# A change to a kernel

A Trainium2 kernel in raw Bass. Each change is traced through the code before it is run; then its result is given, and at the end why.

## The inputs

From the reference program:

~~~python
kernel_name = 'mk_decoder_postln_d1_seqx_r8_d62d4e'
~~~

The reference program's inputs, by name, type and shape:

~~~text
x: float32 [64, 128, 128]
ctx_768: float32 [64, 77, 96]
L0_attn_attention_mask: float32 [4, 128]
L0_attn_rel_embeddings: float32 [64, 128]
L0_attn_Wq: float32 [128, 128]
L0_attn_bq: float32 [128]
L0_attn_Wk: float32 [128, 128]
L0_attn_bk: float32 [128]
L0_attn_Wv: float32 [128, 128]
L0_attn_bv: float32 [128]
L0_attn_Wo: float32 [128, 128]
L0_attn_bo: float32 [128]
L0_attn_ln_scale: float32 [128]
L0_attn_ln_bias: float32 [128]
L0_xattn_W_d2v: float32 [128, 96]
L0_xattn_b_d2v: float32 [128]
L0_xattn_W_img: float32 [128, 128]
L0_xattn_b_img: float32 [128]
L0_xattn_W_txt: float32 [128, 128]
L0_xattn_b_txt: float32 [128]
L0_xattn_W_att0: float32 [64, 128]
L0_xattn_b_att0: float32 [64]
L0_xattn_W_att1: float32 [64, 128]
L0_xattn_b_att1: float32 [64]
L0_xattn_W_f1: float32 [512, 256]
L0_xattn_b_f1: float32 [512]
L0_xattn_W_f2: float32 [128, 512]
L0_xattn_b_f2: float32 [128]
L0_ffn_Wg: float32 [4, 128, 4]
L0_ffn_bg: float32 [4, 4]
L0_ffn_W1: float32 [4, 128, 512]
L0_ffn_b1: float32 [4, 512]
L0_ffn_W2: float32 [4, 512, 128]
L0_ffn_b2: float32 [4, 128]
~~~

## The kernel

This version passes the check below. Parts that the changes do not touch are left out, as marked.

~~~python
import math
from contextlib import ExitStack
import numpy as np
import concourse.bass as bass
from concourse import mybir
F32 = mybir.dt.float32
F16 = mybir.dt.float16
BF16 = mybir.dt.bfloat16
ALU = mybir.AluOpType
ACT = mybir.ActivationFunctionType
AX_X = mybir.AxisListType.X
AX_XY = mybir.AxisListType.XY
RMAX = bass.bass_isa.ReduceOp.max
P = 128
B, S, H = 64, 128, 128
NB = 4
NBLK = B // NB
TOK = NB * S
# ... lines 19 to 30 left out
class Count:
    def __init__(self, sem, per, credit=0):
        self.sem, self.per, self.credit = sem, per, credit
    def at(self, i, n):
        return i * self.per + (n + self.credit)
# ... lines 36 to 46 left out
    out, at = [], 0
# ... lines 48 to 52 left out
        at = end
    return out
def hold(eng, spare, sem, value):
    eng.wait_ge(sem, value)
    eng.sem_inc(spare, 1)
# ... lines 58 to 62 left out
def attention_stage(nc, held, dr, X):
    with ExitStack() as ctx:
        def sb(name, shape, dt=F32):
            return ctx.enter_context(nc.sbuf_tensor("a_" + name, shape, dt))
        def bank(name, dt=F32):
            return ctx.enter_context(nc.psum_tensor("a_" + name, [P, 512], dt))
        def sem(name):
            return held.enter_context(nc.semaphore("a_" + name))
        Wq, Wk, Wv, Wo = (sb(n, [P, H]) for n in ("Wq", "Wk", "Wv", "Wo"))
        bq, bk = sb("bq", [P, 1]), sb("bk", [P, 1])
        bv_all, bo_all, scale_all, bias_all = (sb(n, [P, H]) for n in ("bv_all", "bo_all", "scale_all", "bias_all"))
        keys = sb("keys", [P, 2, 2, WIN], F16)
        ident = sb("ident", [P, P])
# ... lines 76 to 78 left out
        qT = kT = sb("qkT", [P, NB, S])
# ... lines 80 to 87 left out
        T = sb("T", [P, 2, HG, S])
# ... lines 89 to 93 left out
        mx, nm = (sb(n, [P, 2, HG]) for n in ("mx", "nm"))
# ... lines 95 to 97 left out
        R = sb("R", [P, NB, H])
# ... lines 99 to 110 left out
        xb, xT_ps, xT_ok, q_ps, k_ps, v_ps, v_ok, mq, mk, qs_ok = (
            Count(sem(n), 1) for n in
            ("xb", "xT_ps", "xT_ok", "q_ps", "k_ps", "v_ps", "v_ok", "mq", "mk", "qs_ok"))
        q_ok, k_ok = Count(sem("q_ok"), 2), Count(sem("k_ok"), 2)
# ... lines 115 to 118 left out
        s_ps = Count(sem("s_ps"), UNITS)
        t_ok = Count(sem("t_ok"), UNITS, credit=2)
        max_ok = Count(sem("max_ok"), UNITS)
        nm_ok = Count(sem("nm_ok"), UNITS)
        e_ok = Count(sem("e_ok"), UNITS, credit=2)
# ... lines 124 to 132 left out
        r_ok = Count(sem("r_ok"), 1, credit=1)
# ... lines 134 to 136 left out
        spare_pool, spare_dve = sem("spare_pool"), sem("spare_dve")
        block = ctx.enter_context(nc.Block())
# ... lines 139 to 326 left out
        def act_projections(act, i, nxt, which):
            src, dst, halves, bias, done = {"x": (xT_ps, xT, None, 0.0, xT_ok), "q": (q_ps, qT, qH, bq[:, :], q_ok),
# ... lines 329 to 348 left out
        def spread_rows(act, i, nxt, c):
# ... lines 350 to 352 left out
            dst, r0 = (C2P, c * RPC) if c < CHUNKS else (P2C, (c - CHUNKS) * RPC)
# ... lines 354 to 357 left out
        def _(act):
# ... lines 359 to 366 left out
            with act.Fori(0, NBLK) as i:
                for u in range(UNITS + 7):
# ... lines 369 to 375 left out
                    if u < UNITS:
                        act.wait_ge(nm_ok.sem, nm_ok.at(i, u + 1))
                        act.wait_ge(et_ps.sem, et_ps.at(i, u - 2))
                        for h in range(HG):
                            last = act.activation(E[:, u % 3, h, :], T[:, u % 2, h, :], ACT.Exp,
                                                  bias=nm[:, u % 2, h:h + 1], scale=ATT_SCALE)
# ... lines 382 to 500 left out
CTX, DIN = 77, 96
CB4 = NB * CTX
# ... lines 503 to 505 left out
OC = FFN // P
EMB_SCALE = 1.0 / math.sqrt(H)
QUANT = ("d2v", "img", "txt", "att0", "att1", "f1", "f2")
def cross_attention_stage(nc, held, dr, X, CUR):
    used = []
    with ExitStack() as ctx:
        def sb(name, shape, dt=F32):
            return ctx.enter_context(nc.sbuf_tensor("b_" + name, shape, dt))
        def bank(name, dt=F32):
            return ctx.enter_context(nc.psum_tensor("b_" + name, [P, 2048 // mybir.dt.size(dt)], dt))
        def sem(name):
            used.append(ctx.enter_context(nc.semaphore("b_" + name)))
            return used[-1]
        VIS = sb("VIS", [P, B, CTX])
        IMG = sb("IMG", [P, B, CTX])
        KT = [VIS, sb("KT1", [P, B, CTX])]
        shape = {"d2v": (P, 1, DIN), "img": (P, 1, H), "txt": (P, 1, H), "att0": (H // 2, 1, H),
# ... lines 523 to 532 left out
        Wn, Wt, Wb = views(VIS, F32), views(IMG, F32), views(KT[1], BF16)
        QT = {"d2v": sb("QTd2v", [P, 1, P], BF16), "img": sb("QTimg", [P, 1, P], BF16),
              "txt": sb("QTtxt", [P, 1, P], BF16), "att0": sb("QTatt0", [P, 1, P], BF16),
              "att1": sb("QTatt1", [P, 1, P], BF16), "f1": sb("QTf1", [P, 2, FFN], BF16),
              "f2": sb("QTf2", [P, OC, P], BF16)}
        col = {n: sb("c" + n, [P, 1]) for n in ("d2v", "img", "txt", "att0", "att1")}
        bf1 = sb("bf1", [P, OC])
        att_all = sb("att_all", [P, 2, H // 2])
        bf2_all = sb("bf2_all", [P, H])
        wsum = sb("wsum", [P, 7])
        wscale, whalf, wneg = (sb(n, [P, 7]) for n in ("wscale", "whalf", "wneg"))
        ones = sb("ones", [P, P])
        identb = sb("identb", [P, P], BF16)
        ident = sb("ident", [P, P])
        QN = ("ctx", "vis", "img", "x", "cat", "h")
        am, gm, qs, qi = (sb(n, [P, 6]) for n in ("am", "gm", "qs", "qi"))
        sc = sb("sc", [P, 7])
        C = CUR[:, 0:B * DIN].rearrange("p (b d) -> p b d", b=B)
        KV = [sb(f"KV{l}", [P, B, H // 2]) for l in range(2)]
# ... lines 552 to 573 stand in the diff
        half = sb("half", [P, NB])
        loaded, consts = sem("loaded"), sem("consts")
        step = sem("step")
        spare_pool, spare_dve, spare_act = sem("spare_pool"), sem("spare_dve"), sem("spare_act")
        bk = [bank(f"b{n}") for n in range(8)]
        loads = []
        for n in QUANT:
            src = dr["W_" + n]
            loads.append((src.rearrange("(c p) k -> p c k", p=min(P, src.shape[0])), Wn[n][:, :, :]))
        for n in col:
            if n in ("att0", "att1"):
                half_col = dr["b_" + n].rearrange("(p a) -> p a", a=1)
                loads += [(half_col, col[n][0:H // 2, :]), (half_col, col[n][H // 2:H, :])]
            else:
                loads.append((dr["b_" + n].rearrange("(p a) -> p a", a=1), col[n][:, :]))
        loads.append((dr["b_f1"].rearrange("(c p) -> p c", p=P), bf1[:, :]))
        for l in range(2):
            loads.append((dr[f"b_att{l}"].rearrange("(a n) -> a n", a=1).to_broadcast([P, H // 2]), att_all[:, l, :]))
        loads.append((dr["b_f2"].rearrange("(a n) -> a n", a=1).to_broadcast([P, H]), bf2_all[:, :]))
        loads.append((dr["ctx_768"].rearrange("b p d -> p b d"), C[0:CTX, :, :]))
        LOADS = 16 * len(loads)
        with nc.Block() as block:
# ... lines 596 to 599 left out
            def _(sp):
                with nc.allow_non_contiguous_dma(reason="bias columns, once"):
                    for src, dst in loads:
                        sp.dma_start(dst, src).then_inc(loaded, 16)
            @block.gpsimd
            def _(pool):
                identity(pool, ident[:, :], P, consts, 0)
                pool.memset(ones[:, :], 1.0).then_inc(consts, 1)
                pool.memset(half[:, :], -0.5).then_inc(consts, 1)
                pool.wait_ge(consts, 4)
                pool.tensor_copy(identb[:, :], ident[:, :]).then_inc(consts, 1)
# ... lines 611 to 642 left out
            def _(pe):
                pe.wait_ge(w_sum, 1)
                pe.wait_ge(consts, 5)
                pe.matmul(bk[0][:, 0:7], ones[:, :], wsum[:, :], start=True, stop=True).then_inc(w_tot, 1)
# ... lines 647 to 654 left out
            def _(act):
                for t, (name, c, k) in enumerate(tiles):
                    m, n = Wn[name].shape[0], min(P, Wn[name].shape[2] - k * P)
                    dst = QT[name][0:n, k, c * P:c * P + m]
                    act.wait_ge(w_ps, t + 1)
                    src = bk[t % 8][0:n, 0:m // 2].bitcast(BF16)
                    if m < P:
                        act.activation(QT[name][0:n, 0, m:2 * m], src, ACT.Copy)
                    act.activation(dst, src, ACT.Copy).then_inc(w_cp, 1)
        def amax(block, q, src, w=None, more=()):
            red, tot, chain = sem(f"red{q}"), sem(f"tot{q}"), sem(f"qchain{q}")
            @block.gpsimd
            def _(pool):
                pool.wait_ge(red, 1)
                pool.partition_all_reduce(gm[:, q:q + 1], am[:, q:q + 1], P, RMAX).then_inc(tot, 1)
            @block.vector
            def _(dve):
                n = 0
                def link(ins):
                    nonlocal n
                    n += 1
                    ins.then_inc(chain, 1)
                    dve.wait_ge(chain, n)
                m = src.shape[0]
                link(dve.tensor_reduce(am[0:m, q:q + 1], src, AX_XY, ALU.max, apply_absolute_value=True))
                for other in more:
                    link(dve.tensor_reduce(gm[:, q:q + 1], other, AX_X, ALU.max, apply_absolute_value=True))
                    link(dve.tensor_tensor(am[:, q:q + 1], am[:, q:q + 1], gm[:, q:q + 1], ALU.max))
                dve.sem_inc(red, 1)
                dve.wait_ge(tot, 1)
                link(dve.tensor_scalar(qs[:, q:q + 1], gm[:, q:q + 1], 1e-8, 1.0 / 127.0, ALU.max, ALU.mult))
                dve.reciprocal(qi[:, q:q + 1], qs[:, q:q + 1]).then_inc(chain, 1)
# ... lines 687 to 739 stand in the diff
            amax(block, 0, C[0:CTX, :, :], w=(0,))
        linear_pass("v", 0, C, CTX, DIN, True, "d2v", VIS)
        with nc.Block() as block:
            amax(block, 1, VIS[:, :, :], w=(1,))
        linear_pass("i", 1, VIS, P, CTX, False, "img", IMG)
        with nc.Block() as block:
            avg_ok = sem("avg_ok")
            @block.vector
            def _(dve):
                dve.reduce_sum(avg[:, :], IMG[:, :, :], AX_X).then_inc(avg_ok, 1)
                dve.wait_ge(avg_ok, 1)
# ... lines 751 to 829 stand in the diff
                            dve.wait_ge(mx_ok.sem, mx_ok.at(i, n))
# ... lines 831 to 838 stand in the diff
                            dve.reciprocal(ri[:, j, :], sm[:, j, :]).then_inc(ri_ok.sem, 1)
                            dve.wait_ge(ri_ok.sem, ri_ok.at(i, n))
# ... lines 841 to 922 stand in the diff
                flat = FUALL[:, :]
                dve.tensor_scalar(flat, flat, qi[:, 4:5], MAGIC, ALU.mult, ALU.add).then_inc(quant, 1)
                dve.tensor_scalar(qavg32[:, :], avg[:, :], qi[:, 4:5], MAGIC, ALU.mult, ALU.add).then_inc(quant, 1)
                dve.memset(HM[:, :], -3.0e38).then_inc(quant, 1)
                dve.wait_ge(quant, 3)
                dve.tensor_scalar(QF[:, :, :].rearrange("p b s -> p (b s)"), flat, MAGIC, 127.0,
# ... lines 929 to 968 stand in the diff
            Count(sem("y_" + n), 2) for n in ("y_ps", "s_ok", "x_ok", "st_ok", "mv_ok", "var_ok", "rstd_ok", "n_ok",
                                              "t_ps", "t_ok"))
        with nc.Block() as block:
            @block.gpsimd
# ... lines 973 to 995 stand in the diff
                            for oc in range(OC):
# ... lines 997 to 1002 stand in the diff
                            last = pe.transpose(bk[6 + j][:, t * S:(t + 1) * S], R[:, j, t, :], ident[:, :])
# ... lines 1004 to 1016 stand in the diff
                            .then_inc(t_ok.sem, 1)
            @block.vector
            def _(dve):
                with dve.Fori(0, NBLK // 2) as i:
                    for j in range(2):
                        for oc in range(OC):
                            n = j * OC + oc + 1
                            dve.wait_ge(hr_ok.sem, hr_ok.at(i, n))
                            dve.tensor_scalar(HR[:, j, oc, :], HR[:, j, oc, :], qi[:, 5:6], MAGIC,
                                              ALU.mult, ALU.add).then_inc(r_ok.sem, 1)
                            dve.wait_ge(r_ok.sem, r_ok.at(i, n))
                            dve.tensor_scalar(QH[:, j, oc, :], HR[:, j, oc, :], MAGIC, 127.0,
                                              ALU.subtract, ALU.min).then_inc(q_ok.sem, 1)
                    for j in range(2):
                        r = R[:, j, :, :]
                        n = j + 1
                        dve.wait_ge(y_ps.sem, y_ps.at(i, n))
                        dve.scalar_tensor_tensor(r, bk[4 + j][:, :].rearrange("p (b h) -> p b h", b=NB), sc[:, 6:7],
                                                 bf2_all[:, :].rearrange("p (a h) -> p a h", a=1).to_broadcast([P, NB, H]),
                                                 ALU.mult, ALU.add).then_inc(s_ok.sem, 1)
                        dve.wait_ge(s_ok.sem, s_ok.at(i, n))
                        dve.tensor_tensor(r, r, X[:, bass.ds((i * 2 + j) * NB, NB), :], ALU.add).then_inc(x_ok.sem, 1)
# ... lines 1039 to 1042 left out
                        hold(dve, spare_dve, st_ok.sem, st_ok.at(i, n))
# ... lines 1044 to 1047 left out
                        dve.tensor_scalar(rstd[:, j, :], mv[:, j, :, 1], 1e-5, None, ALU.add).then_inc(var_ok.sem, 1)
# ... lines 1049 to 1054 left out
                    for j in range(2):
                        hold(dve, spare_dve, n_ok.sem, n_ok.at(i, j + 1))
# ... lines 1057 to 1060 left out
            def _(sp):
                for s in used:
                    sp.sem_clear(s)
ROUNDS, EXPERTS = 4, 4
WSCALE = 256.0
GROUPS = 2 * EXPERTS
PAIRED = NBLK // 2
def experts_stage(nc, held, dr, CUR):
    with ExitStack() as ctx:
        def sb(name, shape, dt=F32):
            return ctx.enter_context(nc.sbuf_tensor("c_" + name, shape, dt))
        def bank(name, dt=F32):
            return ctx.enter_context(nc.psum_tensor("c_" + name, [P, 2048 // mybir.dt.size(dt)], dt))
        def sem(name):
            return held.enter_context(nc.semaphore("c_" + name))
# ... lines 1076 to 1084 left out
        ident = sb("ident", [P, P], F16)
# ... lines 1086 to 1105 left out
        spare_dve, spare_act, spare_pool = sem("spare_dve"), sem("spare_act"), sem("spare_pool")
# ... lines 1107 to 1115 left out
            def _(sp):
                with nc.allow_non_contiguous_dma(reason="small weights and biases, once"):
                    for src, dst in loads:
                        sp.dma_start(dst, src).then_inc(loaded, 16)
# ... lines 1120 to 1154 left out
        def pairs(name, credit=0):
            return Count(sem(name), 2, credit)
        def groups(name, credit=0):
            return Count(sem(name), GROUPS, credit)
        def chunks(name, credit=0):
# ... lines 1160 to 1165 left out
        h_ps, hf_ok, hh_ok, hl_ok = (chunks(n, c) for n, c in (("h_ps", 0), ("hf_ok", 0), ("hh_ok", 4), ("hl_ok", 4)))
# ... lines 1167 to 1176 left out
        def up(pe, n, g, f):
            j, e, k = g // EXPERTS % 2, g % EXPERTS, g * OC + f
            pe.wait_ge(hh_ok.sem, hh_ok.at(n, k - 3))
            dst, cols = bH[k % 4][:, :], slice(f * P, (f + 1) * P)
# ... lines 1181 to 1183 left out
        def down(pe, n, g, f):
# ... lines 1185 to 1188 left out
            dst = bY[g % 2][:, :]
# ... lines 1190 to 1194 left out
        def gate(pe, n, m):
# ... lines 1196 to 1198 left out
            for t in range(NB):
                dst, tok = bG[:, t * EXPERTS:(t + 1) * EXPERTS], slice(t * P, (t + 1) * P)
# ... lines 1201 to 1218 left out
        with nc.Block() as block:
# ... lines 1220 to 1248 left out
            def hidden(act, n, g, f):
                k = g * OC + f
                act.wait_ge(h_ps.sem, h_ps.at(n, k + 1))
                act.wait_ge(hl_ok.sem, hl_ok.at(n, k - 3))
                act.activation(HF[:, k % 4, :], bH[k % 4][:, :], ACT.Gelu_apprx_tanh,
                               bias=b1[:, g % EXPERTS, f:f + 1], scale=1.0 / WSCALE).then_inc(hf_ok.sem, 1)
                if g >= 1 and f == 0:
                    act.wait_ge(y_ps.sem, y_ps.at(n, g - 1))
                act.activation(Hh[:, g % 2, f, :], bH[k % 4][:, :], ACT.Gelu_apprx_tanh,
                               bias=b1[:, g % EXPERTS, f:f + 1], scale=1.0 / WSCALE).then_inc(hh_ok.sem, 1)
# ... lines 1259 to 1291 left out
            def _(pool):
                def exponentials(n, m):
                    pool.wait_ge(d_ok.sem, d_ok.at(n, m + 1))
                    pool.tensor_tensor(EX[:, :, :].rearrange("p t e -> p (t e)"), euler[:, :],
                                       D[:, :, :].rearrange("p t e -> p (t e)"), ALU.pow).then_inc(ex_ok.sem, 1)
                exponentials(0, 0)
                with pool.Fori(0, PASSES) as n:
                    for m in (1, 2):
                        exponentials(n, m)
            @block.vector
            def _(dve):
# ... lines 1303 to 1306 left out
                def col(t):
# ... lines 1308 to 1387 left out
def output_stage(nc, held, X, CUR, out):
    with ExitStack() as ctx:
        def sb(name, shape, dt=F32):
            return ctx.enter_context(nc.sbuf_tensor("d_" + name, shape, dt))
        def sem(name):
            return held.enter_context(nc.semaphore("d_" + name))
        ident = sb("ident", [P, P])
        half = sb("half", [P, NB])
        CB = sb("CB", [P, 2, TOK])
        R = sb("R", [P, 2, NB, H])
# ... lines 1398 to 1402 left out
        consts, spare_dve, spare_act = sem("consts"), sem("spare_dve"), sem("spare_act")
        cb_ok, t_ps, x_ok, st_ok, mv_ok, var_ok, rstd_ok, n_ok = (
# ... lines 1405 to 1410 left out
            def _(pool):
                identity(pool, ident[:, :], P, consts, 0)
                pool.memset(half[:, :], -0.5).then_inc(consts, 1)
                pool.wait_ge(consts, 3)
                with pool.Fori(0, PAIRED) as i:
                    for j in range(2):
                        pool.wait_ge(var_ok.sem, var_ok.at(i, j + 1))
                        pool.tensor_tensor(rstd[:, j, :], rstd[:, j, :], half[:, :], ALU.pow).then_inc(rstd_ok.sem, 1)
            @block.scalar
            def _(act):
                with act.Fori(0, PAIRED) as i:
                    for j in range(2):
                        act.wait_ge(t_ps.sem, t_ps.at(i, j - 1))
                        act.activation(CB[:, j, :], CUR[:, bass.ds((i * 2 + j) * TOK, TOK)], ACT.Copy)\
                            .then_inc(cb_ok.sem, 1)
            @block.tensor
            def _(pe):
                pe.wait_ge(consts, 3)
                pe.sem_inc(t_ps.sem, t_ps.credit)
                with pe.Fori(0, PAIRED) as i:
                    for j in range(2):
                        pe.wait_ge(cb_ok.sem, cb_ok.at(i, j + 1))
                        hold(pe, spare_act, x_ok.sem, x_ok.at(i, j - 1))
                        for t in range(NB):
                            last = pe.transpose(bT[j][:, t * S:(t + 1) * S], CB[:, j, t * S:(t + 1) * S], ident[:, :])
                        last.then_inc(t_ps.sem, 1)
# ... lines 1437 to 1465 left out
            def _(sp):
                for j in range(2):
                    sp.sem_inc(stored[j].sem, stored[j].credit)
                with sp.Fori(0, PAIRED) as i:
                    for j in range(2):
                        sp.wait_ge(n_ok.sem, n_ok.at(i, j + 1))
                        sp.dma_start(out_rows[:, bass.ds((i * 2 + j) * NB, NB), :], O[:, j, :, :])\
                            .then_inc(stored[j].sem, 16)
                for j in range(2):
                    sp.wait_ge(stored[j].sem, 16 * (PAIRED + 1))
# ... lines 1476 to 1481 left out
        X = ctx.enter_context(nc.sbuf_tensor("X", [P, B + NB, H], F32))
# ... lines 1483 to 1503 left out
~~~

## The check

Each version is built for the chip and then run in the instruction-level simulator with its race detector on. The run must end, and the outputs must be finite and agree with the reference within bounds. A version can fail by a data race, a semaphore race, a deadlock, NaN or inf, wrong values, a read of memory that it has not written, or a refusal by the build. The simulator fills memory that was never written with NaN and refuses most reads of bytes that still belong to an earlier tile.

## Change 1, to the kernel above

~~~diff
--- before.py
+++ after.py
@@ -552,22 +552,21 @@
         avg = sb("avg", [P, B])
         qavg = sb("qavg", [P, B], BF16)
         qavg32 = sb("qavg32", [P, B])
-        r32 = sb("r32", [P, 2, TOK])
-        qb = sb("qb", [P, 2, TOK], BF16)
-        qT = sb("qT", [P, 2, TOK], BF16)
-        FU = sb("FU", [P, 2, NB, S])
-        T = sb("T", [P, 2, NB, CTX])
-        A = sb("A", [P, 2, NB, CTX])
-        AT = sb("AT", [P, 2, NB, S])
-        KB = sb("KB", [P, 2, 2, NB, H])
-        mx, sm, ri = (sb(n, [P, 2, NB]) for n in ("mx", "sm", "ri"))
-        HM, hm = sb("HM", [P, OC]), sb("hm", [P, OC])
+        r32 = sb("r32", [P, 4, TOK])
+        qb = sb("qb", [P, 4, TOK], BF16)
+        qT = sb("qT", [P, 4, TOK], BF16)
+        FU = sb("FU", [P, 4, NB, S])
+        T = sb("T", [P, 4, NB, CTX])
+        A = sb("A", [P, 4, NB, CTX])
+        AT = sb("AT", [P, 4, NB, S])
+        KB = FU[:, :, :, :].rearrange("p j b (l d) -> p j l b d", l=2)
+        mx, sm, ri = (sb(n, [P, 4, NB]) for n in ("mx", "sm", "ri"))
+        HM, hm = sb("HM", [P, 2 * OC]), sb("hm", [P, 2 * OC])
         QF = IMG[:, :, :].rearrange("p b d -> p (b d)").bitcast(BF16)[:, 0:B * S].rearrange("p (b s) -> p b s", b=B)
-        QAB = sb("QAB", [P, 2, NB, S], BF16)
         HR = KT[0][:, :, :].rearrange("p b d -> p (b d)")[:, 0:2 * OC * TOK].rearrange("p (j c t) -> p j c t", j=2, c=OC)
         QH = KT[1][:, :, :].rearrange("p b d -> p (b d)").bitcast(BF16)[:, 0:2 * OC * TOK]\
             .rearrange("p (j c t) -> p j c t", j=2, c=OC)
-        R = sb("R", [P, 2, NB, H])
+        R = AT[:, 0:2, :, :]
         st = sb("st", [P, 2, NB, 6])
         mv = sb("mv", [P, 2, NB, 2])
         rstd = sb("rstd", [P, 2, NB])
@@ -687,53 +686,59 @@
                 for j in w or ():
                     dve.tensor_tensor(sc[:, j:j + 1], wscale[:, j:j + 1], qs[:, q:q + 1], ALU.mult).then_inc(chain, 1)
         def linear_pass(tag, q, src, src_rows, width, transposed, weight, dst):
-            r_ok, q_ok, t_ps, t_ok, m_ps, m_ok = (Count(sem(tag + n), 2) for n in
-                                                  ("r_ok", "q_ok", "t_ps", "t_ok", "m_ps", "m_ok"))
+            r_ok, q_ok, t_ps, t_ok, m_ps = (Count(sem(tag + n), 4) for n in ("r_ok", "q_ok", "t_ps", "t_ok", "m_ps"))
+            m_ok = Count(sem(tag + "m_ok"), 4, credit=4)
             cols = NB * width
             with nc.Block() as block:
                 @block.vector
                 def _(dve):
-                    with dve.Fori(0, NBLK // 2) as i:
-                        for j in range(2):
+                    with dve.Fori(0, NBLK // 4) as i:
+                        for j in range(4):
+                            hold(dve, spare_dve, m_ok.sem, m_ok.at(i, j - 3))
                             dve.tensor_scalar(r32[0:src_rows, j, 0:cols].rearrange("p (b d) -> p b d", b=NB),
-                                              src[0:src_rows, bass.ds((i * 2 + j) * NB, NB), :],
+                                              src[0:src_rows, bass.ds((i * 4 + j) * NB, NB), :],
                                               qi[0:src_rows, q:q + 1], MAGIC, ALU.mult, ALU.add).then_inc(r_ok.sem, 1)
-                        for j in range(2):
+                        for j in range(4):
                             dve.wait_ge(r_ok.sem, r_ok.at(i, j + 1))
                             dve.tensor_scalar(qb[0:src_rows, j, 0:cols], r32[0:src_rows, j, 0:cols], MAGIC, 127.0,
                                               ALU.subtract, ALU.min).then_inc(q_ok.sem, 1)
-                            hold(dve, spare_dve, m_ok.sem, m_ok.at(i, j + 1))
                 @block.tensor
                 def _(pe):
-                    with pe.Fori(0, NBLK // 2) as i:
-                        for j in range(2):
-                            pe.wait_ge(q_ok.sem, q_ok.at(i, j + 1))
-                            rhs = qb[:, j, 0:CB4]
-                            if transposed:
+                    with pe.Fori(0, NBLK // 4) as i:
+                        if transposed:
+                            for j in range(4):
+                                pe.wait_ge(q_ok.sem, q_ok.at(i, j + 1))
                                 for b in range(NB):
                                     last = pe.transpose(bk[j][0:width, b * PITCH // 2:(b + 1) * PITCH // 2].bitcast(BF16)
                                                         [:, 0:src_rows],
                                                         qb[0:src_rows, j, b * width:(b + 1) * width],
                                                         identb[0:src_rows, 0:src_rows])
                                 last.then_inc(t_ps.sem, 1)
+                        for j in range(4):
+                            if transposed:
                                 pe.wait_ge(t_ok.sem, t_ok.at(i, j + 1))
                                 rhs = qT[0:width, j, 0:CB4]
-                            pe.matmul(bk[2 + j][:, 0:CB4], QT[weight][0:rhs.shape[0], 0, :], rhs,
+                            else:
+                                pe.wait_ge(q_ok.sem, q_ok.at(i, j + 1))
+                                rhs = qb[:, j, 0:CB4]
+                            pe.matmul(bk[4 + j][:, 0:CB4], QT[weight][0:rhs.shape[0], 0, :], rhs,
                                       start=True, stop=True).then_inc(m_ps.sem, 1)
                 @block.scalar
                 def _(act):
                     jw = QUANT.index(weight)
-                    with act.Fori(0, NBLK // 2) as i:
-                        for j in range(2):
-                            if transposed:
+                    act.sem_inc(m_ok.sem, m_ok.credit)
+                    with act.Fori(0, NBLK // 4) as i:
+                        if transposed:
+                            for j in range(4):
                                 act.wait_ge(t_ps.sem, t_ps.at(i, j + 1))
                                 act.activation(qT[0:width, j, 0:CB4].rearrange("p (b c) -> p b c", b=NB),
                                                bk[j][0:width, 0:NB * PITCH // 2].bitcast(BF16)
                                                .rearrange("p (b c) -> p b c", b=NB)[:, :, 0:CTX],
                                                ACT.Copy).then_inc(t_ok.sem, 1)
+                        for j in range(4):
                             act.wait_ge(m_ps.sem, m_ps.at(i, j + 1))
-                            act.activation(dst[:, bass.ds((i * 2 + j) * NB, NB), :],
-                                           bk[2 + j][:, 0:CB4].rearrange("p (b c) -> p b c", b=NB),
+                            act.activation(dst[:, bass.ds((i * 4 + j) * NB, NB), :],
+                                           bk[4 + j][:, 0:CB4].rearrange("p (b c) -> p b c", b=NB),
                                            ACT.Identity, bias=col[weight][:, :],
                                            scale=sc[:, jw:jw + 1]).then_inc(m_ok.sem, 1)
         with nc.Block() as block:
@@ -751,79 +756,98 @@
                 dve.tensor_scalar(avg[:, :], avg[:, :], 1.0 / CTX, None, ALU.mult).then_inc(avg_ok, 1)
                 dve.wait_ge(avg_ok, 2)
             amax(block, 2, IMG[:, :, :], w=(3, 4))
-        linear_pass("k0", 2, IMG, P, CTX, False, "att0", KT[0])
-        linear_pass("k1", 2, IMG, P, CTX, False, "att1", KT[1])
-        r_ok, q_ok, m_ps = (Count(sem("kv_" + n), 2) for n in ("r_ok", "q_ok", "m_ps"))
-        s_ok, m_ok = Count(sem("kv_s_ok"), 4), Count(sem("kv_m_ok"), 4)
+        r_ok, q_ok, m_ps = (Count(sem("k_" + n), 4) for n in ("r_ok", "q_ok", "m_ps"))
+        m_ok, kv_ok = Count(sem("k_m_ok"), 4, credit=2), Count(sem("k_kv_ok"), 4, credit=4)
         with nc.Block() as block:
             @block.vector
             def _(dve):
-                with dve.Fori(0, NBLK // 2) as i:
-                    for j in range(2):
+                dve.sem_inc(kv_ok.sem, kv_ok.credit)
+                with dve.Fori(0, NBLK // 4) as i:
+                    for j in range(4):
                         dve.tensor_scalar(r32[:, j, 0:CB4].rearrange("p (b d) -> p b d", b=NB),
-                                          IMG[:, bass.ds((i * 2 + j) * NB, NB), :],
+                                          IMG[:, bass.ds((i * 4 + j) * NB, NB), :],
                                           qi[:, 2:3], MAGIC, ALU.mult, ALU.add).then_inc(r_ok.sem, 1)
-                    for j in range(2):
+                    for j in range(4):
                         dve.wait_ge(r_ok.sem, r_ok.at(i, j + 1))
                         dve.tensor_scalar(qb[:, j, 0:CB4], r32[:, j, 0:CB4], MAGIC, 127.0,
                                           ALU.subtract, ALU.min).then_inc(q_ok.sem, 1)
-                    for j in range(2):
-                        dve.wait_ge(m_ps.sem, m_ps.at(i, j + 1))
+                    for j in range(4):
+                        hold(dve, spare_dve, m_ok.sem, m_ok.at(i, j + 1))
                         for l in range(2):
-                            dve.tensor_scalar(KB[0:CTX, j, l, :, 0:H // 2],
-                                              bk[j][0:CTX, :].rearrange("p (b l d) -> p b l d", b=NB, l=2)[:, :, l, :],
-                                              sc[0:CTX, 3 + l:4 + l], None, ALU.mult).then_inc(s_ok.sem, 1)
-                    for j in range(2):
-                        for l in range(2):
-                            hold(dve, spare_dve, s_ok.sem, s_ok.at(i, 2 * j + l + 1))
-                            dve.tensor_tensor(KV[l][0:CTX, bass.ds((i * 2 + j) * NB, NB), :],
-                                              KB[0:CTX, j, l, :, 0:H // 2],
-                                              att_all[0:CTX, l, :].rearrange("p (a d) -> p a d", a=1)
-                                              .to_broadcast([CTX, NB, H // 2]), ALU.add).then_inc(m_ok.sem, 1)
+                            last = dve.tensor_tensor(KV[l][0:CTX, bass.ds((i * 4 + j) * NB, NB), :],
+                                                     KB[0:CTX, j, l, :, :],
+                                                     att_all[0:CTX, l, :].rearrange("p (a d) -> p a d", a=1)
+                                                     .to_broadcast([CTX, NB, H // 2]), ALU.add)
+                        last.then_inc(kv_ok.sem, 1)
             @block.tensor
             def _(pe):
-                with pe.Fori(0, NBLK // 2) as i:
-                    for j in range(2):
+                with pe.Fori(0, NBLK // 4) as i:
+                    for j in range(4):
                         pe.wait_ge(q_ok.sem, q_ok.at(i, j + 1))
+                        pe.wait_ge(m_ok.sem, m_ok.at(i, j - 1))
+                        at = 3 * (j % 2)
+                        for l in range(2):
+                            pe.matmul(bk[at + l][:, 0:CB4], QT[f"att{l}"][:, 0, :], qb[:, j, 0:CB4], start=True, stop=True)
                         for b in range(NB):
                             for l in range(2):
-                                last = pe.matmul(bk[j][0:CTX, b * H + l * H // 2:b * H + (l + 1) * H // 2],
+                                last = pe.matmul(bk[at + 2][0:CTX, b * H + l * H // 2:b * H + (l + 1) * H // 2],
                                                  qb[:, j, b * CTX:(b + 1) * CTX], QT[f"att{l}"][:, 0, 0:H // 2],
                                                  start=True, stop=True)
                         last.then_inc(m_ps.sem, 1)
+            @block.scalar
+            def _(act):
+                act.sem_inc(m_ok.sem, m_ok.credit)
+                with act.Fori(0, NBLK // 4) as i:
+                    for j in range(4):
+                        at = 3 * (j % 2)
+                        act.wait_ge(kv_ok.sem, kv_ok.at(i, j - 3))
+                        act.wait_ge(m_ps.sem, m_ps.at(i, j + 1))
+                        for l in range(2):
+                            act.activation(KB[0:CTX, j, l, :, :],
+                                           bk[at + 2][0:CTX, :].rearrange("p (b l d) -> p b l d", b=NB, l=2)[:, :, l, :],
+                                           ACT.Identity, scale=sc[0:CTX, 3 + l:4 + l])
+                        for l in range(2):
+                            last = act.activation(KT[l][:, bass.ds((i * 4 + j) * NB, NB), :],
+                                                  bk[at + l][:, 0:CB4].rearrange("p (b c) -> p b c", b=NB),
+                                                  ACT.Identity, bias=col[f"att{l}"][:, :], scale=sc[:, 3 + l:4 + l])
+                        last.then_inc(m_ok.sem, 1)
         with nc.Block() as block:
             amax(block, 3, X[:, 0:B, :], w=(2,))
         FUALL = CUR
-        r_ok, q_ok, t_ps, t_ok, f_ps, f_ok = (Count(sem("t_" + n), 2) for n in
+        KK = r32[:, :, :].rearrange("p j (b e) -> p j b e", b=NB)
+        r_ok, q_ok, t_ps, t_ok, f_ps, f_ok = (Count(sem("t_" + n), 4) for n in
                                               ("r_ok", "q_ok", "t_ps", "t_ok", "f_ps", "f_ok"))
-        kb, s_ps, mx_ok, su_ok, e_ok, sm_ok, ri_ok, a_ok, at_ps, at_ok, v_ps, u_ok = (
-            Count(sem("t_" + n), 4) for n in ("kb", "s_ps", "mx_ok", "su_ok", "e_ok", "sm_ok", "ri_ok", "a_ok",
+        kk, s_ps, mx_ok, su_ok, e_ok, sm_ok, ri_ok, a_ok, at_ps, at_ok, v_ps, u_ok = (
+            Count(sem("t_" + n), 8) for n in ("kk", "s_ps", "mx_ok", "su_ok", "e_ok", "sm_ok", "ri_ok", "a_ok",
                                               "at_ps", "at_ok", "v_ps", "u_ok"))
-        PAIRS = [(l, j) for l in range(2) for j in range(2)]
         with nc.Block() as block:
             @block.gpsimd
             def _(pool):
-                with pool.Fori(0, NBLK // 2) as i:
-                    for n, (l, j) in enumerate(PAIRS):
-                        hold(pool, spare_pool, q_ok.sem, q_ok.at(i, j + 1))
-                        for d in range(2):
-                            last = pool.tensor_copy(KB[0:CTX, j, l, :, d * H // 2:(d + 1) * H // 2],
-                                                    KV[l][0:CTX, bass.ds((i * 2 + j) * NB, NB), :])
-                        last.then_inc(kb.sem, 1)
+                with pool.Fori(0, NBLK // 4) as i:
+                    for l in range(2):
+                        for j in range(4):
+                            if l == 0:
+                                hold(pool, spare_pool, q_ok.sem, q_ok.at(i, j + 1))
+                            else:
+                                hold(pool, spare_pool, v_ps.sem, v_ps.at(i, j + 1))
+                            for d in range(2):
+                                last = pool.tensor_copy(KK[0:CTX, j, :, d * H // 2:(d + 1) * H // 2],
+                                                        KV[l][0:CTX, bass.ds((i * 4 + j) * NB, NB), :])
+                            last.then_inc(kk.sem, 1)
             @block.vector
             def _(dve):
-                with dve.Fori(0, NBLK // 2) as i:
-                    for j in range(2):
+                with dve.Fori(0, NBLK // 4) as i:
+                    for j in range(4):
                         dve.tensor_scalar(r32[:, j, :].rearrange("p (b d) -> p b d", b=NB),
-                                          X[:, bass.ds((i * 2 + j) * NB, NB), :],
+                                          X[:, bass.ds((i * 4 + j) * NB, NB), :],
                                           qi[:, 3:4], MAGIC, ALU.mult, ALU.add).then_inc(r_ok.sem, 1)
-                    for j in range(2):
+                    for j in range(4):
                         dve.wait_ge(r_ok.sem, r_ok.at(i, j + 1))
                         dve.tensor_scalar(qb[:, j, :], r32[:, j, :], MAGIC, 127.0,
                                           ALU.subtract, ALU.min).then_inc(q_ok.sem, 1)
                     for l in range(2):
-                        for j in range(2):
-                            n = 2 * l + j + 1
+                        for j in range(4):
+                            n = 4 * l + j + 1
                             ps = bk[j][:, 0:CB4].rearrange("p (b c) -> p b c", b=NB)
                             dve.wait_ge(s_ps.sem, s_ps.at(i, n))
                             dve.reduce_max(mx[:, j, :], ps, AX_X).then_inc(mx_ok.sem, 1)
@@ -831,8 +855,8 @@
                             dve.tensor_tensor(T[:, j, :, :], ps,
                                               mx[:, j, :].rearrange("p (b a) -> p b a", a=1).to_broadcast([P, NB, CTX]),
                                               ALU.subtract).then_inc(su_ok.sem, 1)
-                        for j in range(2):
-                            n = 2 * l + j + 1
+                        for j in range(4):
+                            n = 4 * l + j + 1
                             dve.wait_ge(e_ok.sem, e_ok.at(i, n))
                             dve.reduce_sum(sm[:, j, :], A[:, j, :, :], AX_X).then_inc(sm_ok.sem, 1)
                             dve.wait_ge(sm_ok.sem, sm_ok.at(i, n))
@@ -841,82 +865,83 @@
                             dve.tensor_tensor(T[:, j, :, :], A[:, j, :, :],
                                               ri[:, j, :].rearrange("p (b a) -> p b a", a=1).to_broadcast([P, NB, CTX]),
                                               ALU.mult).then_inc(a_ok.sem, 1)
-                        for j in range(2):
-                            n = 2 * l + j + 1
+                        for j in range(4):
+                            n = 4 * l + j + 1
                             src = FU[:, j, :, :].rearrange("p b s -> p (b s)")
-                            dst = src if l == 0 else FUALL[:, bass.ds((i * 2 + j) * TOK, TOK)]
+                            dst = src if l == 0 else FUALL[:, bass.ds((i * 4 + j) * TOK, TOK)]
                             dve.wait_ge(v_ps.sem, v_ps.at(i, n))
                             if l == 1:
                                 hold(dve, spare_dve, v_ps.sem, v_ps.at(i, n))
-                            dve.scalar_tensor_tensor(dst, bk[4 + j][:, :], 0.1, src,
+                            dve.scalar_tensor_tensor(dst, bk[j][:, :], 0.1, src,
                                                      ALU.mult, ALU.add).then_inc(u_ok.sem, 1)
             @block.tensor
             def _(pe):
-                with pe.Fori(0, NBLK // 2) as i:
-                    for j in range(2):
+                with pe.Fori(0, NBLK // 4) as i:
+                    for j in range(4):
                         pe.wait_ge(q_ok.sem, q_ok.at(i, j + 1))
                         for b in range(NB):
                             last = pe.transpose(bk[j][:, b * S // 2:(b + 1) * S // 2].bitcast(BF16),
                                                 qb[:, j, b * S:(b + 1) * S], identb[:, :])
                         last.then_inc(t_ps.sem, 1)
-                    for j in range(2):
+                    for j in range(4):
                         pe.wait_ge(t_ok.sem, t_ok.at(i, j + 1))
-                        pe.matmul(bk[2 + j][:, :], QT["txt"][:, 0, :], qT[:, j, :], start=True, stop=True)\
+                        pe.matmul(bk[4 + j][:, :], QT["txt"][:, 0, :], qT[:, j, :], start=True, stop=True)\
                             .then_inc(f_ps.sem, 1)
                     for l in range(2):
-                        for j in range(2):
-                            n = 2 * l + j + 1
+                        for j in range(4):
+                            n = 4 * l + j + 1
                             if l == 0:
                                 pe.wait_ge(f_ok.sem, f_ok.at(i, j + 1))
                             else:
                                 pe.wait_ge(u_ok.sem, u_ok.at(i, j + 1))
                             for b in range(NB):
                                 last = pe.matmul(bk[j][:, b * CTX:(b + 1) * CTX], FU[:, j, b, :],
-                                                 KT[l][:, bass.ds((i * 2 + j) * NB + b, 1), :], start=True, stop=True)
+                                                 KT[l][:, bass.ds((i * 4 + j) * NB + b, 1), :], start=True, stop=True)
                             last.then_inc(s_ps.sem, 1)
-                        for j in range(2):
-                            n = 2 * l + j + 1
+                        for j in range(4):
+                            n = 4 * l + j + 1
                             pe.wait_ge(a_ok.sem, a_ok.at(i, n))
                             for b in range(NB):
-                                last = pe.transpose(bk[2 + j][0:CTX, b * S:(b + 1) * S], T[:, j, b, :], ident[:, :])
+                                last = pe.transpose(bk[4 + j][0:CTX, b * S:(b + 1) * S], T[:, j, b, :], ident[:, :])
                             last.then_inc(at_ps.sem, 1)
-                        for j in range(2):
-                            n = 2 * l + j + 1
+                        for j in range(4):
+                            n = 4 * l + j + 1
                             pe.wait_ge(at_ok.sem, at_ok.at(i, n))
-                            pe.wait_ge(kb.sem, kb.at(i, n))
+                            pe.wait_ge(kk.sem, kk.at(i, n))
                             for b in range(NB):
-                                last = pe.matmul(bk[4 + j][:, b * S:(b + 1) * S], KB[0:CTX, j, l, b, :],
-                                                 AT[0:CTX, j, b, :], start=True, stop=True)
+                                last = pe.matmul(bk[j][:, b * S:(b + 1) * S],
+                                                 KK[0:CTX, j, b, :], AT[0:CTX, j, b, :], start=True, stop=True)
                             last.then_inc(v_ps.sem, 1)
             @block.scalar
             def _(act):
-                with act.Fori(0, NBLK // 2) as i:
-                    for j in range(2):
+                with act.Fori(0, NBLK // 4) as i:
+                    for j in range(4):
                         act.wait_ge(t_ps.sem, t_ps.at(i, j + 1))
                         act.activation(qT[:, j, :], bk[j][:, 0:TOK // 2].bitcast(BF16), ACT.Copy).then_inc(t_ok.sem, 1)
-                    for j in range(2):
+                    for j in range(4):
                         act.wait_ge(f_ps.sem, f_ps.at(i, j + 1))
-                        act.activation(FU[:, j, :, :].rearrange("p b s -> p (b s)"), bk[2 + j][:, :], ACT.Identity,
+                        act.activation(FU[:, j, :, :].rearrange("p b s -> p (b s)"), bk[4 + j][:, :], ACT.Identity,
                                        bias=col["txt"][:, :], scale=sc[:, 2:3]).then_inc(f_ok.sem, 1)
                     for l in range(2):
-                        for j in range(2):
-                            n = 2 * l + j + 1
+                        for j in range(4):
+                            n = 4 * l + j + 1
                             act.wait_ge(su_ok.sem, su_ok.at(i, n))
                             act.activation(A[:, j, :, :], T[:, j, :, :], ACT.Exp, scale=EMB_SCALE).then_inc(e_ok.sem, 1)
-                        for j in range(2):
-                            n = 2 * l + j + 1
+                        for j in range(4):
+                            n = 4 * l + j + 1
                             act.wait_ge(at_ps.sem, at_ps.at(i, n))
-                            act.activation(AT[0:CTX, j, :, :].rearrange("p b s -> p (b s)"), bk[2 + j][0:CTX, :],
+                            act.activation(AT[0:CTX, j, :, :].rearrange("p b s -> p (b s)"), bk[4 + j][0:CTX, :],
                                            ACT.Copy).then_inc(at_ok.sem, 1)
         with nc.Block() as block:
             amax(block, 4, FUALL[:, :].rearrange("p (b s) -> p b s", b=B), w=(5,), more=(avg[:, :],))
         quant = sem("quant")
-        qab, h_ps, hr_ok = Count(sem("h_qab"), 1), Count(sem("h_ps"), OC), Count(sem("h_red"), OC, credit=OC)
+        h_ps, hr_ok = Count(sem("h_ps"), 2 * OC), Count(sem("h_red"), 2 * OC, credit=2 * OC)
         hm_ok = Count(sem("h_max"), 1)
-        def hidden(pe, i, j, oc, dst):
-            blk = i if j is None else i * 2 + j
+        def hidden(pe, blk, oc, dst):
             pe.matmul(dst, QT["f1"][:, 0, oc * P:(oc + 1) * P], QF[:, bass.ds(blk * NB, NB), :], start=True, stop=False)
-            return pe.matmul(dst, QT["f1"][:, 1, oc * P:(oc + 1) * P], QAB[:, j or 0, :, :], start=False, stop=True)
+            return pe.matmul(dst, QT["f1"][:, 1, oc * P:(oc + 1) * P],
+                             qavg[:, bass.ds(blk * NB, NB)].rearrange("p (b a) -> p b a", a=1)
+                             .to_broadcast([P, NB, S]), start=False, stop=True)
         with nc.Block() as block:
             @block.vector
             def _(dve):
@@ -929,40 +954,31 @@
                                   ALU.subtract, ALU.min).then_inc(quant, 1)
                 dve.tensor_scalar(qavg[:, :], qavg32[:, :], MAGIC, 127.0, ALU.subtract, ALU.min).then_inc(quant, 1)
                 dve.sem_inc(hr_ok.sem, hr_ok.credit)
-                with dve.Fori(0, NBLK) as i:
-                    for oc in range(OC):
-                        dve.wait_ge(h_ps.sem, h_ps.at(i, oc + 1))
-                        dve.reduce_max(hm[:, oc:oc + 1], bk[oc][:, :], AX_X).then_inc(hr_ok.sem, 1)
-                    dve.wait_ge(hr_ok.sem, hr_ok.at(i, OC))
+                with dve.Fori(0, NBLK // 2) as i:
+                    for n in range(2 * OC):
+                        dve.wait_ge(h_ps.sem, h_ps.at(i, n + 1))
+                        dve.reduce_max(hm[:, n:n + 1], bk[n][:, :], AX_X).then_inc(hr_ok.sem, 1)
+                    dve.wait_ge(hr_ok.sem, hr_ok.at(i, 2 * OC))
                     dve.tensor_tensor(HM[:, :], HM[:, :], hm[:, :], ALU.max).then_inc(hm_ok.sem, 1)
                     hold(dve, spare_dve, hm_ok.sem, hm_ok.at(i, 1))
-            @block.gpsimd
-            def _(pool):
-                pool.wait_ge(quant, 5)
-                with pool.Fori(0, NBLK) as i:
-                    hold(pool, spare_pool, hr_ok.sem, hr_ok.at(i, 0))
-                    pool.tensor_copy(QAB[:, 0, :, :], qavg[:, bass.ds(i * NB, NB)].rearrange("p (b a) -> p b a", a=1)
-                                     .to_broadcast([P, NB, S])).then_inc(qab.sem, 1)
             @block.tensor
             def _(pe):
                 pe.wait_ge(quant, 5)
-                with pe.Fori(0, NBLK) as i:
-                    hold(pe, spare_act, qab.sem, qab.at(i, 1))
-                    for oc in range(OC):
-                        hold(pe, spare_act, hr_ok.sem, hr_ok.at(i, oc + 1 - OC))
-                        hidden(pe, i, None, oc, bk[oc][:, :]).then_inc(h_ps.sem, 1)
+                with pe.Fori(0, NBLK // 2) as i:
+                    for n in range(2 * OC):
+                        hold(pe, spare_act, hr_ok.sem, hr_ok.at(i, n + 1 - 2 * OC))
+                        hidden(pe, i * 2 + n // OC, n % OC, bk[n][:, :]).then_inc(h_ps.sem, 1)
         with nc.Block() as block:
             hv = sem("hv")
             @block.scalar
             def _(act):
-                for oc in range(OC):
-                    act.activation(hm[:, oc:oc + 1], HM[:, oc:oc + 1], ACT.Relu, bias=bf1[:, oc:oc + 1],
+                for n in range(2 * OC):
+                    act.activation(hm[:, n:n + 1], HM[:, n:n + 1], ACT.Relu, bias=bf1[:, n % OC:n % OC + 1],
                                    scale=sc[:, 5:6]).then_inc(hv, 1)
             @block.vector
             def _(dve):
-                dve.wait_ge(hv, OC)
+                dve.wait_ge(hv, 2 * OC)
             amax(block, 5, hm[:, :].rearrange("p (a c) -> p a c", a=1), w=(6,))
-        qab = Count(sem("y_qab"), 2)
         h_ps, hr_ok, r_ok, q_ok = (Count(sem("y_" + n), 2 * OC, credit=c) for n, c in
                                    (("h_ps", 0), ("hr_ok", OC), ("r_ok", 0), ("q_ok", 0)))
         y_ps, s_ok, x_ok, st_ok, mv_ok, var_ok, rstd_ok, n_ok, t_ps, t_ok = (
@@ -973,23 +989,17 @@
             def _(pool):
                 with pool.Fori(0, NBLK // 2) as i:
                     for j in range(2):
-                        if j == 0:
-                            pool.wait_ge(hr_ok.sem, hr_ok.at(i, 0))
-                            pool.sem_inc(spare_pool, 1)
-                        pool.tensor_copy(QAB[:, j, :, :], qavg[:, bass.ds((i * 2 + j) * NB, NB)]
-                                         .rearrange("p (b a) -> p b a", a=1).to_broadcast([P, NB, S]))\
-                            .then_inc(qab.sem, 1)
-                    for j in range(2):
                         pool.wait_ge(var_ok.sem, var_ok.at(i, j + 1))
                         pool.tensor_tensor(rstd[:, j, :], rstd[:, j, :], half[:, :], ALU.pow).then_inc(rstd_ok.sem, 1)
             @block.tensor
             def _(pe):
+                def hidden_chunks(i, nxt):
+                    for n in range(2 * OC):
+                        hold(pe, spare_act, hr_ok.sem, hr_ok.at(i, 2 * OC * nxt + n + 1 - OC))
+                        blk = ((i + 1) & (NBLK // 2 - 1)) * 2 + n // OC if nxt else n // OC
+                        hidden(pe, blk, n % OC, bk[n % OC][:, :]).then_inc(h_ps.sem, 1)
+                hidden_chunks(0, 0)
                 with pe.Fori(0, NBLK // 2) as i:
-                    for j in range(2):
-                        hold(pe, spare_act, qab.sem, qab.at(i, j + 1))
-                        for oc in range(OC):
-                            hold(pe, spare_act, hr_ok.sem, hr_ok.at(i, j * OC + oc + 1 - OC))
-                            hidden(pe, i, j, oc, bk[oc][:, :]).then_inc(h_ps.sem, 1)
                     for j in range(2):
                         pe.wait_ge(q_ok.sem, q_ok.at(i, (j + 1) * OC))
                         for t in range(NB):
@@ -997,6 +1007,7 @@
                                 last = pe.matmul(bk[4 + j][:, t * H:(t + 1) * H], QH[:, j, oc, t * S:(t + 1) * S],
                                                  QT["f2"][:, oc, :], start=oc == 0, stop=oc == OC - 1)
                         last.then_inc(y_ps.sem, 1)
+                    hidden_chunks(i, 1)
                     for j in range(2):
                         pe.wait_ge(n_ok.sem, n_ok.at(i, j + 1))
                         for t in range(NB):
@@ -1004,13 +1015,16 @@
                         last.then_inc(t_ps.sem, 1)
             @block.scalar
             def _(act):
+                def relus(i, nxt):
+                    for n in range(2 * OC):
+                        j, oc = n // OC, n % OC
+                        act.wait_ge(h_ps.sem, h_ps.at(i, 2 * OC * nxt + n + 1))
+                        act.activation(HR[:, j, oc, :], bk[oc][:, :], ACT.Relu, bias=bf1[:, oc:oc + 1],
+                                       scale=sc[:, 5:6]).then_inc(hr_ok.sem, 1)
                 act.sem_inc(hr_ok.sem, hr_ok.credit)
+                relus(0, 0)
                 with act.Fori(0, NBLK // 2) as i:
-                    for j in range(2):
-                        for oc in range(OC):
-                            act.wait_ge(h_ps.sem, h_ps.at(i, j * OC + oc + 1))
-                            act.activation(HR[:, j, oc, :], bk[oc][:, :], ACT.Relu, bias=bf1[:, oc:oc + 1],
-                                           scale=sc[:, 5:6]).then_inc(hr_ok.sem, 1)
+                    relus(i, 1)
                     for j in range(2):
                         act.wait_ge(t_ps.sem, t_ps.at(i, j + 1))
                         act.activation(CUR[:, bass.ds((i * 2 + j) * TOK, TOK)], bk[6 + j][:, :], ACT.Copy)\
~~~

### Trace

1. The diff, in order.
   - Buffers: r32, qb, qT, FU, T, A, AT, mx, sm, ri go from 2 to 4 slots. KB becomes a view of FU and R a view of AT[:, 0:2]. QAB goes, and HM and hm widen to 8.
   - linear_pass: four blocks per trip, banks 0-3 for transposes and 4-7 for products, m_ok credit 4.
   - K/V: the k0 and k1 passes and the kv block merge, using banks 0-5, m_ok credit 2 and kv_ok credit 4.
   - Cross-attention: four blocks per trip, KK views r32, the value product moves to bk[j], and pool fills KK per layer.
   - Hidden maximum: 8 banks, with qavg broadcast straight into the matmul.
   - Final block: the QAB copies go, and hidden chunks and relus run one trip ahead.

2. Space, per partition in bytes. Added: r32 4096, qb 2048, qT 2048, FU 4096, T 2464, A 2464, AT 4096, small ones 96+32. That is 21440. Removed: KB 16384, QAB 2048, R 4096, or 22528. Net -1088, so space does not grow.

3. linear_pass. Does `hold(dve, spare_dve, m_ok.sem, m_ok.at(i, j - 3))` protect qb? The value is 4i+j+1. Trip 0 asks for 1..4, met by the credit 4. Trip 1, j=0 asks for 5, the evacuation of block 0. Trip 3, j=3 asks for 16, reached after 12 evacuations. That evacuation follows m_ps, so the transpose, qT and product of the old block j are finished, and q_ok gates the new PE work on banks j and 4+j. The r32 read for the old block fed the same chain. For "v", qT[0:96, j, 0:308] is written by ACT before t_ok. Closed by m_ok.

4. K/V block, PSUM. `pe.wait_ge(m_ok.sem, m_ok.at(i, j - 1))` is 4i+j+1 with credit 2. Block 4i+j therefore needs 4i+j-1 evacuations, so the block two earlier, owner of the same three banks, is done. For i=0: 1, 2, 3, 4, which need 0, 0, 1, 2 evacuations. The last, i=3 j=3, needs 14. Right.

5. K/V block, KB. ACT waits kv_ok.at(i, j-3) = 4i+j+1 against credit 4, so slot j's add from the previous trip is complete. DVE holds m_ok.at(i, j+1) = 4i+j+3, reached by evacuation 4i+j+1, whose increment sits on the last of ACT's four ordered instructions. qb is rewritten only after DVE has held all four evacuations. KB[0:77, j, l] is [77, 4, 64], matching the PSUM view. VIS serves as KT[0] and has no reader left, since this block quantises IMG. QT["att0"][:, 0, :] has 128 columns, both halves written by the two preparation copies. FU is not otherwise live here. Closed.

6. KK over r32. Can pool overwrite values still needed? For l=0 it holds q_ok.at(i, j+1), after DVE read r32[j] into qb. For l=1 it holds v_ps.at(i, j+1), after PE read the l=0 keys of slot j. PE waits kk.at(i, n) with n=4l+j+1, matching pool's order. For trip 1 the count for l=1, j=0 is 8+5=13, the thirteenth fill. DVE rewrites r32 after waiting v_ps up to 8(i+1), so all reads are over. Only rows 0:77 are filled and only those are read. Closed.

7. Value product in bk[j]. It waits at_ok, which follows a_ok, e_ok and su_ok, so both DVE reads of the scores are over. Scores for l=1 wait u_ok.at(i, j+1), the l=0 reader. The next trip's transpose into bk[j] waits q_ok of that trip, which DVE raises after its l=1 u instruction. Is that an order? The Trainium skill's PSUM page states the VectorE queue as strict FIFO, and its VectorE page has a following op start after the pipeline drains, unless that op is not held. The later q_ok also has an r_ok wait before it, so the u read is behind it. Closed by the queue.

8. Banks 4+j: f is read by ACT before f_ok, and the scores wait for it before the transposes. Each at_ps writing is read before at_ok, which PE waits before the value product, thus before l=1 and the next trip. AT is rewritten after at_ps, behind PE's earlier value products. T for l=1 follows s_ps, behind PE's l=0 transposes. FU's next write follows f_ps, t_ok and q_ok of that trip, behind the last u. No overlap.

9. Hidden maximum. PE asks hr_ok.at(i, n-7) = 8i+n+1 with credit 8, so bank n's reduction of the previous trip is done. DVE waits 8i+16 before the HM maximum: all eight reductions. HM[:, n] belongs to chunk n%4, and the bias uses n % OC, so the maximum over both halves is the true one. hv reaches 8. qavg is written before quant reaches 5. The operand is a bf16 [P, 4, 128] read with step 0 inside; it is a source with its partitions in dim 0, as the SBUF page of the Trainium skill asks.

10. Final block, chunks one trip ahead (OC=4, as two halves of HR fit 4096 of 4928 elements and OC banks sit below bank 4). PE hold: hr_ok.at(i, 8+n-3) = 8i+n+9, needing 8i+n+5 relus. Chunk 8(i+1)+n reuses the bank of chunk number 8i+n+5 counted from 1. Right. Start: values 1..8 against credit 4, with relus(0, 0) supplying the rest. End: i=7 issues chunks up to 72 and ACT waits h_ps 72. The index is ((7+1)&7)*2 = 0, in range. Neither side stalls.

11. Does relus(i, 1) overwrite HR while DVE still uses it? The chunks come after `pe.wait_ge(q_ok.sem, q_ok.at(i, (j + 1) * OC))` for both j, so all eight QH writes, the last HR readers, are complete. QH of trip i+1 follows hr_ok for those relus, whose matmuls stand behind PE's y matmuls of trip i. Closed.

12. Banks 6+j: formerly relus of trip i+1 came after the copies of trip i; now they precede them. Could transposes of trip i+1 overtake the ACT copy of trip i? Before them PE runs hidden_chunks(i+1, 1), where n=4 needs 8(i+1)+9 = 8(i+2)+1 relus. That relu belongs to relus(i+1, 1), issued on ACT after both copies of trip i. For i=0 it is relu 17, after the copies in trip 0. The order survives through the ACT FIFO.

13. Banks 4+j: y of trip i+1 follows PE's n_ok wait of trip i, behind s_ok. R is rewritten after y_ps of i+1, behind the transposes of trip i. AT has no other user here. Pool's pow keeps its var_ok wait, and rstd had no tie to the QAB copies. Some lines of the normalisation are left out and unchanged.

14. The riskiest new access is the transpose into bk[6+j] after the relus moved ahead; `hr_ok.at(i, 2 * OC * nxt + n + 1 - OC)` at n=4 closes it. The residue is the builder's view of the masked index and of the step-0 moving operand. No fault was found, so the forecast is a pass.

Verdict before the run: it passes the check (chance of passing: 83 in 100).

### Result

The version passed the check.

## Why change 1 passed

A near version failed with a data race:

~~~text
RaceCondition: Single-core race (core 0)
WRITE(b_r32) without proper synchronization with prior op READ(b_r32) which is DVE instruction #2308, but this WRITE is only synchronized with DVE instructions through #2307.
Prior Instruction I-3650 : DVE TensorScalarPtr wait:S[b_vr_ok]>=R[DVE_tmp_3615] out=[dt.bfloat16@b_qb_set:[[2048, 77], [1, 384]]] in=[dt.float32@b_r32_set:[[2048, 77], [1, 384]], 12582912, 127] op0=AluOpType.subtract reverse0=False op1=AluOpType.min reverse1=False apply_transpose=False is_tensor_scalar_addr=False is_scalar_tensor_tensor=False is_tensor_tensor_scan=False negate_second_output=False  update:S[b_vq_ok]++1
[cut]
~~~

From that version to this one (the hunks that bear on the fault; 3 others are left out):

~~~diff
--- before.py
+++ after.py
@@ -695,9 +695,9 @@
                     with dve.Fori(0, NBLK // 4) as i:
                         for j in range(4):
+                            hold(dve, spare_dve, m_ok.sem, m_ok.at(i, j - 3))
                             dve.tensor_scalar(r32[0:src_rows, j, 0:cols].rearrange("p (b d) -> p b d", b=NB),
                                               src[0:src_rows, bass.ds((i * 4 + j) * NB, NB), :],
                                               qi[0:src_rows, q:q + 1], MAGIC, ALU.mult, ALU.add).then_inc(r_ok.sem, 1)
                         for j in range(4):
-                            hold(dve, spare_dve, m_ok.sem, m_ok.at(i, j - 3))
                             dve.wait_ge(r_ok.sem, r_ok.at(i, j + 1))
                             dve.tensor_scalar(qb[0:src_rows, j, 0:cols], r32[0:src_rows, j, 0:cols], MAGIC, 127.0,
~~~

The riskiest place is reuse of an `r32` slot in `linear_pass`: `dve.tensor_scalar(r32[...` in one trip overwrites what the previous trip's `qb` instruction reads. The line `hold(dve, spare_dve, m_ok.sem, m_ok.at(i, j - 3))` now stands before that write. Its value is 4i+j+1. With credit 4 it needs 4i+j-3 evacuations, which includes slot j of the previous trip. That evacuation follows `m_ps` and `q_ok`, so the read has completed.

In the near version the same hold stood in the second loop, after all four writes. At its last use in trip i it asks for 4i+4, meaning only 4i evacuations, all from earlier trips. Nothing then showed DVE that trip i's reads were complete. The message names that pair: a write to `b_r32` against DVE read #2308, on 77 partitions, waiting on `b_vr_ok`, so it is the "v" pass. It is synchronised only through #2307. That is likely slot 3's `r32` write, covered by the last `r_ok` wait, with #2308 as slot 0's read.

The deciding rule comes from the message: queue order on DVE is not accepted as completion, so a wait or an explicit drain must cover the read. Before the change, `m_ok.at(i, j + 1)` after each `qb` instruction did so. Whether the near version's order would harm a chip is not run.

The trace in hindsight. Step 3 decided it: its count 4i+j+1 is right and it ties the `r32` read to the same chain. Step 2 is false: "KB 16384". KB held 2·2·4·128 floats, 8192 bytes, so 14336 bytes were removed, not "22528", and the net is +7104, not "-1088". The build's acceptance settles that it fits. Step 7 leans on the VectorE drain, which the Trainium skill says is no data-visibility fence; the cross-engine `q_ok` increment on a later DVE instruction carries the order. Step 10's OC=4 rests on left-out lines, inferred from banks. Step 13 rests partly on the left-out `n_ok` producer. Step 14 ranks the transposes above `r32`, whose near version failed. The pass settles its doubts about the masked index and the step-0 operand for build and simulator only.

To carry over. When a change moves a completion wait between two loops of one engine that reuse slots across trips, check that the wait stands before the first overwrite and that its count covers that slot's last read, even when both are on the same DVE queue.
